# A change to a kernel

A Trainium2 kernel in raw Bass. Each change is traced through the code before it is run; then its result is given, and at the end why.

## The inputs

From the reference program:

~~~python
kernel_name = 'mk_conv_attn_hybrid_d2_conv_nchw256_r2_5ba38e'
~~~

The reference program's inputs, by name, type and shape:

~~~text
x: float32 [2, 128, 32, 32]
L0_conv_wq: float32 [128, 128]
L0_conv_bq: float32 [128]
L0_conv_wk: float32 [128, 128]
L0_conv_bk: float32 [128]
L0_conv_wv: float32 [128, 128]
L0_conv_bv: float32 [128]
L0_conv_gamma: float32 [128]
L0_conv_beta: float32 [128]
L1_attn_Wqkv: float32 [128, 3072]
L1_attn_bqkv: float32 [3072]
L1_attn_W0: float32 [1024, 128]
L1_attn_b0: float32 [128]
L1_ffn_Wr: float32 [128, 8]
L1_ffn_br: float32 [8]
L1_ffn_W1: float32 [8, 128, 256]
L1_ffn_b1: float32 [8, 256]
L1_ffn_W2: float32 [8, 256, 128]
L1_ffn_b2: float32 [8, 128]
L1_ffn_gamma: float32 [128]
L1_ffn_beta: float32 [128]
~~~

## The kernel

This version passes the check below. Parts that the changes do not touch are left out, as marked.

~~~python
from contextlib import ExitStack
import concourse.bass as bass
from concourse import mybir
F32 = mybir.dt.float32
BF16 = mybir.dt.bfloat16
F32R = mybir.dt.float32r
U32 = mybir.dt.uint32
ALU = mybir.AluOpType
ACT = mybir.ActivationFunctionType
AX_X = mybir.AxisListType.X
P = 128
NEG = -1.0e30
BIG = 3.0e38
BAND_KEYS = 362
def build(nc, t):
    x_in, out = t["x"], t["out"]
    B, C, H, W = x_in.shape
    HW = H * W
    N = B * HW
    assert C == P and W == 32 and B == 2
    GN_SIZE = C // 32
    BAND = BAND_KEYS
    KEYS = 3 * P
    BLOCKS = HW // P
    RUN = 16
    LINES = HW // RUN
    SHEARED = HW + RUN * RUN
    BUFS = 4
    D = C
    HEADS = t["L1_attn_Wqkv"].shape[1] // (3 * D)
    GROUP_AT = [0]
    for r in range(3):
        GROUP_AT.append(GROUP_AT[-1] + (HW - r + 2) // 3)
    SCORE_SCALE = float(D) ** -0.5
    TILES = HW // P
    PER_IMAGE = TILES
    E = t["L1_ffn_Wr"].shape[1]
# ... lines 38 to 54 left out
    with ctx:
        def sb(name, shape, dt=F32):
            return ctx.enter_context(nc.sbuf_tensor(name, shape, dt))
        def sem(name):
            return ctx.enter_context(nc.semaphore(name))
        ps = ctx.enter_context(nc.psum_tensor("ps", [P, 8 * 512], F32))
        def bank(n, lo=0, hi=512, rows=P):
            return ps[0:rows, n * 512 + lo:n * 512 + hi]
        def slot(n, lo=0, hi=1024):
            return ps[:, n * 1024 + lo:n * 1024 + hi]
        ident = sb("ident", [P, P])
        ident_b = sb("ident_b", [P, P], BF16)
# ... lines 67 to 70 left out
        head_sel = sb("head_sel", [9 * HEADS, HEADS, P], BF16)
# ... lines 72 to 76 left out
        NROWS = NVEC + E * FC + E
        NCOLS = NROWS + 3 * HEADS
        cols = sb("cols", [P, NCOLS])
        VEC = {n: cols[:, i:i + 1] for i, n in enumerate(
            ["L0_conv_bq", "L0_conv_bk", "L0_conv_bv", "L0_conv_gamma", "L0_conv_beta",
             "L1_attn_b0", "L1_ffn_gamma", "L1_ffn_beta"])}
        b1_all = cols[:, NVEC:NVEC + E * FC].rearrange("p (e f) -> p e f", f=FC)
        b2_all = cols[:, NVEC + E * FC:NROWS]
        bqkv = cols[:, NROWS:NCOLS].rearrange("p (j h) -> p j h", j=3)
        wqkv = sb("wqkv", [P, HEADS, 3, D])
        bqkv_q = sb("bqkv_q", [P, 3, HEADS])
        w0 = sb("w0", [P, HEADS, D])
# ... lines 89 to 92 left out
        xq = sb("xq", [P, N])
        centred = xq
        with ExitStack() as conv_only:
            conv_k_hi, conv_k_lo = (
                conv_only.enter_context(nc.sbuf_tensor(n, [P, 2, HW], F32R)) for n in ("conv_k_hi", "conv_k_lo"))
        squares = sb("squares", [P, N])
        xn = sb("xn", [P, N])
        queries_full = xq[:, 0:HW]
        vtok = sb("vtok", [P, 2, BLOCKS, C])
        conv_e = sb("conv_e", [P, 2, SHEARED])
        conv_o = conv_e[:, :, :].rearrange("p b n -> p (b n)")[:, 0:N]
        x1 = sb("x1", [P, N])
        ROWS = N // P
        mean_window = sb("mean_window", [P, 2 * ROWS - 1])
        row_sel = sb("row_sel", [ROWS, ROWS, P])
        rstd = sb("rstd", [ROWS, 2, P])
        norm_eps = sb("norm_eps", [P, 1])
        st = sb("st", [P, 64])
        bn6 = sb("bn6", [P, 6, 6])
# ... lines 112 to 117 left out
        with ExitStack() as middle:
            kT_hi, kT_lo, qT_hi, qT_lo = (
                middle.enter_context(nc.sbuf_tensor(n, [P, 2, HW], F32R)) for n in ("kT_hi", "kT_lo", "qT_hi", "qT_lo"))
        with ExitStack() as values_phase:
            t1, _, xs = (values_phase.enter_context(nc.sbuf_tensor(n, shape, F32)) for n, shape in (
# ... lines 123 to 131 left out
        precip = sb("precip", [P, BUFS])
        with ExitStack() as key_input:
            xk = key_input.enter_context(nc.sbuf_tensor("xk", [P, 2, HW], F32))
# ... lines 135 to 140 stand in the diff
        diag_junk = sb("diag_junk", [P, P])
        diag_all = sb("diag_all", [P, HEADS * 2 * TILES])
        nmax_all = sb("nmax_all", [P, HEADS * 2 * TILES])
# ... lines 144 to 148 left out
        vb = sb("vb", [P, 3, HEADS])
        vb_rest = sb("vb_rest", [P, 3, HEADS])
        vb3 = sb("vb3", [P, 3, 3, 3, HEADS], BF16)
# ... lines 152 to 164 stand in the diff
        b2sum = sb("b2sum", [P, 2])
        rt = sb("rt", [P, 12, 2, E])
# ... lines 167 to 170 left out
        hid = conv_o[:, :].rearrange("p (n f c) -> p n f c", n=2, f=FC)
        tokens_out = xv[:, :, :].rearrange("p b n -> p (b n)")
# ... lines 173 to 180 stand in the diff
        gn_stats, gn_apart, gn_square, gn_var, gn_root, gn_rstd = (sem(n) for n in (
            "gn_stats", "gn_apart", "gn_square", "gn_var", "gn_root", "gn_rstd"))
        ws_ready = [sem(f"ws_ready{b}") for b in range(2)]
        cb_ps, cb_sb = (sem(n) for n in ("cb_ps", "cb_sb"))
        k_ps, k_sb, k_lo_sb, q_ps, q_sb, q_lo_sb, v_ps, v_sb = (sem(n) for n in (
            "k_ps", "k_sb", "k_lo_sb", "q_ps", "q_sb", "q_lo_sb", "v_ps", "v_sb"))
# ... lines 187 to 195 stand in the diff
            return {n: sem(f"ln{k}_{n}") for n in (
                "mean", "centred", "square", "var", "sqrt", "rstd", "spread", "out")}
        LN = [ln_sems(k) for k in range(3)]
        k_hi, k_split, q_hi, q_full, q_split = (sem(n) for n in ("k_hi", "k_split", "q_hi", "q_full", "q_split"))
        job_ps, exp_done, tile_maxed = (sem(n) for n in ("job_ps", "exp_done", "tile_maxed"))
        bq_ready = sem("bq_ready")
        a_exp, a_sum, a3_ready, aT_ps, aT_sb = (sem(n) for n in ("a_exp", "a_sum", "a3_ready", "aT_ps", "aT_sb"))
        xv_ready = sem("xv_ready")
        ab_ps, xs_sb, xs_used = (sem(n) for n in ("ab_ps", "xs_sb", "xs_used"))
        t1_ready, t1_beta = sem("t1_ready"), sem("t1_beta")
        mb_ready, lg_ps, r_in, r_exp = (sem(n) for n in ("mb_ready", "logits_ps", "r_in", "r_exp"))
        idx_ready, w1_ready, w2_ready = sem("idx_ready"), sem("w1_ready"), sem("w2_ready")
        h_ps, h_full, h_sb, h_lo, y_ps, u_ready = (sem(n) for n in (
# ... lines 209 to 215 stand in the diff
        CHUNKS = HW // 512
        def score_bank(n):
# ... lines 218 to 220 left out
        def conv_at(step, lag):
            return step - lag if 0 <= step - lag < CONV_TILES else None
# ... lines 223 to 236 left out
        THIRDS = ((0, 22, 0), (22, 43, 2), (43, 64, 1))
        UNITS = 2 * HEADS
        SLOTS = 4
        def unit(u):
            return u // HEADS, u % HEADS
        def unit_jobs(u):
            jobs = []
# ... lines 244 to 254 stand in the diff
            return JOB_AT[job] % SLOTS
        SUMS_SLOT = (1, 0)
        block = ctx.enter_context(nc.Block())
        @block.sync
        def _(sp):
            for b in range(2):
                sp.dma_start(xq[:, b * HW:(b + 1) * HW], t["x_queries"][:, b, :]).then_inc(xq_in[b], 16)
# ... lines 262 to 267 stand in the diff
            sp.dma_start(w1[:, :, :], t["L1_ffn_W1"].rearrange("e c f -> c e f")).then_inc(ffn_in, 16)
            sp.dma_start(w2[:, :, :, :],
                         t["L1_ffn_W2"].rearrange("e (g f) c -> f e g c", f=P)).then_inc(ffn_in, 16)
            sp.dma_start(wr[:, :], t["L1_ffn_Wr"]).then_inc(ffn_in, 16)
            sp.dma_start(br[:, :], t["L1_ffn_br"].rearrange("(a e) -> a e", a=1)).then_inc(ffn_in, 16)
            of = out.rearrange("b c h w -> c b (h w)")
            for n in range(4):
                sp.wait_ge(out_ready, n + 1)
                b, half = n // 2, n % 2
                sp.dma_start(of[:, b, half * 512:(half + 1) * 512],
                             conv_o[:, n * 512:(n + 1) * 512]).then_inc(out_sem, 16)
            sp.wait_ge(out_sem, 64)
        @block.gpsimd
        def _(pool):
            g = nc.gpsimd
            count = [0]
            def step(inst):
                inst.then_inc(pool_step, 1)
                count[0] += 1
                pool.wait_ge(pool_step, count[0])
# ... lines 288 to 308 left out
            for part in range(3):
                inst = g.affine_select(out=head_sel[:, :, :], in_=head_sel[:, :, :], compare_op=ALU.not_equal,
# ... lines 311 to 314 left out
                else:
                    inst.then_inc(consts, 1)
            g.memset(probs[:, :, BAND:KEYS], 0.0).then_inc(zeroed, 1)
            g.memset(conv_e[:, :, :], 0.0).then_inc(zeroed, 1)
            pool.wait_ge(conv_w_in, 16)
            pool.wait_ge(gn_rstd, 4)
            g.tensor_scalar(conv_ws[:, 1, 1:3, :], conv_wT[:, 1:3, :], st[:, 23:24], 1.0, ALU.mult, ALU.mult)\
                .then_inc(ws_ready[1], 1)
            g.tensor_scalar(conv_ws[:, 1, 0, :], conv_wT[:, 0, :], st[:, 23:24], -1.0, ALU.mult, ALU.mult)\
# ... lines 324 to 329 stand in the diff
                    g.tensor_copy(vb3[:, :, part, copy, :], src[:, :, :]).then_inc(vb3_ready, 1)
                pool.wait_ge(vb3_ready, 3 * part + 3)
                if rest is not None:
                    step(g.tensor_tensor(rest[:, :, :], src[:, :, :], vb3[:, :, part, 0, :], ALU.subtract))
            def queries_remainder(u):
                pool.wait_ge(q_full, 3 * u + 3)
                g.tensor_tensor(qT_lo[:, u % 2, :], queries_full, qT_hi[:, u % 2, :].bitcast(F32), ALU.subtract)\
                    .then_inc(q_split, 1)
# ... lines 338 to 344 stand in the diff
                            g.tensor_copy(xv[:, image, lo:hi], xn[:, tok:tok + hi - lo]).then_inc(xv_ready, 1)
            for c in range(4):
                pool.wait_ge(xn_hi_ready, c + 1)
                at = slice(c * 512, (c + 1) * 512)
                g.tensor_tensor(xn_lo[:, at], xn[:, at], xn_hi[:, at].bitcast(F32), ALU.subtract)\
# ... lines 350 to 362 left out
        def _(act):
# ... lines 364 to 368 left out
            def load_table(function):
                n = probes[0]
                probes[0] += 1
                a.activation(table_probe[:, n:n + 1], ones[:, 0:1], function)
# ... lines 373 to 406 left out
            for s in range(CONV_STEPS):
                n = conv_at(s, LAG_T)
                if n is not None:
                    act.wait_ge(ct_ps, n + 1)
                    a.copy(probsT[:, n % BUFS, :], bank(out_bank(n), 0, KEYS)).then_inc(ct_sb, 1)
                n = conv_at(s, 0)
                if n is not None:
                    act.wait_ge(cm_sb, n + 1)
                    a.activation(probs[:, n % BUFS, 0:BAND], probs[:, n % BUFS, 0:BAND], ACT.Exp,
                                 bias=negmax[:, n % BUFS:n % BUFS + 1], scale=-1.0,
                                 accum_out=psums[:, n % BUFS:n % BUFS + 1]).then_inc(ce_sb, 1)
                n = conv_at(s, LAG_V)
                if n is not None:
# ... lines 420 to 424 left out
                    a.activation(sheared(b, i), bank(out_bank(n), KEYS, 512).rearrange("p (j r) -> p j r", r=RUN),
                                 ACT.Identity, bias=conv_b[:, 2, b:b + 1]).then_inc(cx_sb, 1)
                if s in STEP_JOB:
# ... lines 428 to 453 stand in the diff
                             ACT.Square).then_inc(LN[k]["square"], 1)
            def root(k, n, var_bank):
# ... lines 456 to 468 stand in the diff
                act.wait_ge(job_ps, JOB_AT["keys", u, 0] + 1)
                for lo, hi, j, _ in groups(1, b):
                    a.activation(kT_hi[:, u % 2, lo:hi], slot(job_slot(("keys", u, 0)), lo, hi), ACT.Identity,
                                 bias=bqkv[:, j, h:h + 1]).then_inc(k_hi, 1)
            def evacuate_queries(u):
                b, h = unit(u)
                act.wait_ge(job_ps, JOB_AT["queries", u, 0] + 1)
                if u:
                    act.wait_ge(q_split, u)
                for dst, signal in ((qT_hi[:, u % 2, :], q_hi), (queries_full, q_full)):
                    for lo, hi, j, _ in groups(0, b):
                        a.activation(dst[:, lo:hi], slot(job_slot(("queries", u, 0)), lo, hi), ACT.Identity,
                                     bias=bqkv_q[:, j, h:h + 1], scale=SCORE_SCALE).then_inc(signal, 1)
            def exponential(u, n):
# ... lines 483 to 486 left out
                a.activation(exps[:, n % 2, :], slot(job_slot(("score", u, n))), ACT.Exp,
                             bias=nmax_all[:, col:col + 1], accum_out=sum_all[:, col:col + 1]).then_inc(exp_done, 1)
            def weights_exponential(b):
                act.wait_ge(a_sum, b + 1)
                at = slice(b * HEADS * TILES, (b + 1) * HEADS * TILES)
                a.activation(a_all[:, at], a_rest[:, at], ACT.Exp).then_inc(a_exp, 1)
            def take_turned(b, n):
                if b:
                    act.wait_ge(aT_ps, 1)
                else:
                    act.wait_ge(job_ps, JOB_AT["turned", 0, 0] + 1)
# ... lines 498 to 503 stand in the diff
                        evacuate_keys(u + 1)
                    if n == 1 and u + 1 < UNITS:
                        evacuate_queries(u + 1)
# ... lines 507 to 513 stand in the diff
            load_table(ACT.Sqrt)
            def add_beta(b):
                act.wait_ge(t1_ready, 3 * b + 3)
                at = slice(b * HW, (b + 1) * HW)
                a.activation(x1[:, at], t1[:, at], ACT.Identity, bias=VEC["L1_ffn_beta"]).then_inc(t1_beta, 1)
            def round_tokens(c):
                act.wait_ge(LN[1]["out"], c + 1)
                a.copy(xn_hi[:, c * 512:(c + 1) * 512], xn[:, c * 512:(c + 1) * 512]).then_inc(xn_hi_ready, 1)
            square(1, 0)
            square(1, 1)
            root(1, 0, 2)
            add_beta(0)
            square(1, 2)
            square(1, 3)
            root(1, 1, 4)
            load_table(ACT.Exp)
            round_tokens(0)
            round_tokens(1)
            add_beta(1)
            round_tokens(2)
            round_tokens(3)
            for n, (src, e_at, col) in enumerate((
# ... lines 536 to 567 left out
        def _(pe):
# ... lines 569 to 602 left out
            def taken(kind, c):
                pe.wait_ge({"k": k_lo_sb, "q": q_lo_sb, "v": v_sb}[kind], c + 1)
# ... lines 605 to 627 left out
            for s in range(CONV_STEPS):
# ... lines 629 to 649 left out
                if n is not None:
# ... lines 651 to 662 left out
                    last.then_inc(ct_ps, 1)
                n = conv_at(s, LAG_V)
                if n is not None:
# ... lines 666 to 668 left out
                    for k in range(3):
                        last = mm(bank(out_bank(n), KEYS, 512), vtok[:, b, (i + k) % BLOCKS, :],
                                  probsT[:, n % BUFS, k * P:(k + 1) * P], start=(k == 0), stop=(k == 2))
                    last.then_inc(co_ps, 1)
                step_job(s)
                if s == 0:
# ... lines 675 to 700 stand in the diff
            def variances(k, part, n, c):
                chunks = LN_PARTS[k][part]
                pe.wait_ge(LN[k]["square"], c + 1)
                for i in range(4 * c, 4 * c + 4):
                    last = mm(bank(n, 0, P, rows=ROWS), mean_window[:, ROWS - 1 - i:2 * ROWS - 1 - i],
                              squares[:, i * P:(i + 1) * P], start=i == 4 * chunks[0],
                              stop=i == 4 * chunks[-1] + 3)
                if c == chunks[-1]:
                    last.then_inc(LN[k]["var"], 1)
            def spread(k, c, n):
                part = [c in chunks for chunks in LN_PARTS[k]].index(True)
                pe.wait_ge(LN[k]["rstd"], part + 1)
                for i in range(4 * c, 4 * c + 4):
                    last = mm(bank(n, i % 4 * P, (i % 4 + 1) * P), row_sel[:, i, :], rstd[:, part, :],
# ... lines 715 to 742 stand in the diff
                kind, u, n = JOBS[g - SLOTS]
                if kind == "score":
                    pe.wait_ge(exp_done, u * TILES + n + 1)
                elif kind == "keys":
# ... lines 747 to 752 stand in the diff
                b, h = unit(u)
                section = 1 if kind == "keys" else 0
                slot_free(JOB_AT[kind, u, 0])
                for at, n, j, tok in segments(section, b):
                    last = mm(slot(job_slot((kind, u, 0)), at, at + n), wqkv[:, h, j, :], xn[:, tok:tok + n],
                              start=True, stop=True)
                last.then_inc(job_ps, 1)
            def scores(u, tile):
# ... lines 761 to 766 left out
                for half in range(2):
                    at = slice(half * 512, (half + 1) * 512)
# ... lines 769 to 771 left out
                    last = mm(tgt, keys_lo, qT_hi[:, u % 2, at], start=False, stop=True)
                last.then_inc(job_ps, 1)
            def turn(b, n, signal):
                pe.wait_ge(a3_ready, 3 * b + 3)
                tgt = bank(n, rows=9 * HEADS).bitcast(BF16)
                for i in range(TILES):
                    last = nc.tensor.transpose(tgt[:, i * P:(i + 1) * P],
# ... lines 779 to 791 stand in the diff
                else:
                    project(kind, u)
            def value_biases(b):
                opened = set()
                for at, n, j, _ in segments(2, b):
                    first = at // 512 not in opened
                    opened.add(at // 512)
                    mm(slot(SUMS_SLOT[b], at, at + n), vbT[:, j, :], aT[:, b, at:at + n], start=first, stop=False,
                       skip_group_check=True)
            def broadcast(u):
                b, h = unit(u)
                if u >= 2:
                    pe.wait_ge(xs_sb, u - 1)
                for half in range(2):
                    last = mm(slot(2 + u % 2, half * 512, (half + 1) * 512), head_sel[:, h, :],
                              aT[:, b, half * 512:(half + 1) * 512], start=True, stop=True)
                last.then_inc(ab_ps, 1)
            def value_products(u):
                b, h = unit(u)
                pe.wait_ge(xs_sb, u + 1)
                for at, n, j, _ in segments(2, b):
                    last = mm(slot(SUMS_SLOT[b], at, at + n), fold[:, h, j, :], xs[:, u % 2, at:at + n],
                              start=False, stop=False, skip_group_check=True)
                last.then_inc(xs_used, 1)
# ... lines 816 to 822 left out
            for u in range(UNITS):
# ... lines 824 to 830 left out
                if u == 3:
                    pe.wait_ge(exp_done, UNITS * TILES)
                    turn(1, 2 * SUMS_SLOT[1], aT_ps)
                if u == 11:
                    pe.wait_ge(t1_ready, 3)
                    channel_means(1, 0, t1, "mean", 2)
                    channel_means(1, 1, t1, "mean", 3)
                if u == 14:
                    pe.wait_ge(LN[1]["centred"], 2)
                    variances(1, 0, 2, 0)
                    variances(1, 0, 2, 1)
            spread(1, 0, 2)
            spread(1, 1, 3)
            pe.wait_ge(t1_ready, 6)
            channel_means(1, 2, t1, "mean", 0)
            channel_means(1, 3, t1, "mean", 1)
            variances(1, 1, 4, 2)
            variances(1, 1, 4, 3)
            spread(1, 2, 5)
            spread(1, 3, 6)
            pe.wait_ge(ffn_in, 64)
            for c in range(4):
                pe.wait_ge(mb_ready, c + 1)
                b = c // 2
                mm(bank(2, b * E, (b + 1) * E), mbb[:, c, :], wr[:, :], start=c % 2 == 0, stop=False)
                if c % 2:
                    last = mm(bank(2, b * E, (b + 1) * E), ones[0:1, :], br[:, :], start=False, stop=True)
            last.then_inc(lg_ps, 1)
            def hidden(n):
                b, half, k = n // 4, n // 2 % 2, n % 2
# ... lines 861 to 864 left out
                at = slice((n // 2) * 512, (n // 2 + 1) * 512)
# ... lines 866 to 910 left out
        def _(dve):
            v = nc.vector
            count = [0]
            def step(inst):
                inst.then_inc(dve_step, 1)
                count[0] += 1
                dve.wait_ge(dve_step, count[0])
# ... lines 918 to 1019 left out
            channel_stats(1, 768, 896, 15)
            channel_stats(1, 896, HW, 16)
# ... lines 1022 to 1045 stand in the diff
                                ALU.subtract).then_inc(LN[k]["centred"], 1)
            def reciprocals(k, n):
                dve.wait_ge(LN[k]["sqrt"], n + 1)
                v.reciprocal(rstd[:, n, :], rstd[:, n, :]).then_inc(LN[k]["rstd"], 1)
            def normalise(k, c, spread_bank, out_to, sums=None):
                dve.wait_ge(LN[k]["spread"], c + 1)
                at = slice(c * 512, (c + 1) * 512)
                if sums is None:
                    inst = v.tensor_tensor(out_to[:, at], centred[:, at], bank(spread_bank), ALU.mult)
                else:
                    inst = v.tensor_tensor_reduce(out=out_to[:, at], in0=bank(spread_bank), in1=centred[:, at],
# ... lines 1057 to 1069 stand in the diff
                for lo, hi, j, _ in groups(1, b):
                    inst = v.scalar_tensor_tensor(kT_lo[:, u % 2, lo:hi], slot(job_slot(("keys", u, 0)), lo, hi),
                                                  bqkv[:, j, h:h + 1], kT_hi[:, u % 2, lo:hi].bitcast(F32),
                                                  ALU.add, ALU.subtract)
                inst.then_inc(k_split, 1)
            def maximum(u, tile):
                col = u * TILES + tile
                place = job_slot(("score", u, tile))
                dve.wait_ge(job_ps, JOB_AT["score", u, tile] + 1)
# ... lines 1079 to 1103 left out
            def weights_next(b, n, whole, rest):
                dve.wait_ge(a3_ready, 3 * b + n)
                step(v.tensor_tensor(by_tile(rest, b), by_tile(whole, b),
                                     a3[:, b * TILES:(b + 1) * TILES, 0, n - 1, :], ALU.subtract))
                weights_part(b, n, rest)
            keys_remainder(0)
            for u in range(UNITS):
                for n in range(TILES):
# ... lines 1112 to 1117 stand in the diff
                        weights_first(0)
                    if (u, n) == (HEADS, 6):
                        weights_next(0, 1, a_all, a_rest)
                    if (u, n) == (HEADS, 7):
                        weights_next(0, 2, a_rest, a_all)
            dve.wait_ge(xv_ready, 6)
            def scale_tokens(u):
                b, h = unit(u)
                dve.wait_ge(ab_ps, u + 1)
                if u >= 2:
                    dve.wait_ge(xs_used, u - 1)
                v.tensor_tensor(xs[:, u % 2, :], xv[:, b, :], slot(2 + u % 2), ALU.mult).then_inc(xs_sb, 1)
            def add_values(b, r):
                if r == 0:
                    dve.wait_ge(xs_used, (b + 1) * HEADS)
                lo, hi = GROUP_AT[r], GROUP_AT[r + 1]
                v.scalar_tensor_tensor(t1[:, b * HW + r:(b + 1) * HW:3], slot(SUMS_SLOT[b], lo, hi),
                                       VEC["L1_attn_b0"], x1[:, b * HW + r:(b + 1) * HW:3], ALU.add, ALU.add)\
                    .then_inc(t1_ready, 1)
            for u in range(UNITS):
# ... lines 1138 to 1143 left out
                    weights_next(1, 1, a_all, a_rest)
                    weights_next(1, 2, a_rest, a_all)
                if 9 <= u <= 11:
                    add_values(0, u - 9)
                if u in (13, 14):
                    dve.wait_ge(t1_ready, 3)
                    centre(1, u - 13, t1, u - 11)
            reciprocals(1, 0)
            for r in range(3):
                add_values(1, r)
            normalise(1, 0, 2, xn, mb[:, 0:1])
            normalise(1, 1, 3, xn, mb[:, 1:2])
            dve.wait_ge(t1_ready, 6)
            centre(1, 2, t1, 0)
            centre(1, 3, t1, 1)
            def chunk_mean(c):
                dve.wait_ge(LN[1]["out"], c + 1)
                v.tensor_scalar(mbb[:, c, :], ones[:, :], mb[:, c:c + 1], 1.0 / HW, ALU.mult, ALU.mult)\
                    .then_inc(mb_ready, 1)
            chunk_mean(0)
            chunk_mean(1)
            reciprocals(1, 1)
            normalise(1, 2, 5, xn, mb[:, 2:3])
            normalise(1, 3, 6, xn, mb[:, 3:4])
            chunk_mean(2)
            chunk_mean(3)
            def softmax_input(src, col):
                v.tensor_reduce(rs_[:, col, :], src, AX_X, ALU.max, negate=True).then_inc(r_in, 1)
            def softmax_output(n, e_at, out_at, col):
                dve.wait_ge(r_exp, n)
                step(v.reciprocal(rs_[:, col + 1, :], rs_[:, col, :]))
                for b in range(2):
                    v.tensor_scalar(rt[:, out_at, b, :], rt[:, e_at, b, :], rs_[:, col + 1, b:b + 1], None,
                                    ALU.mult).then_inc(dve_step, 1)
# ... lines 1178 to 1262 left out
def kernel(**inputs):
# ... lines 1264 to 1274 left out
    _, _, h, w = inputs["x"].shape
    hw = h * w
    place = np.arange(hw)
    of_query = (48 * (place // 16) + 49 * (place % 16)) % hw
    turned = np.empty(hw, dtype=np.int64)
# ... lines 1280 to 1290 left out
    heads = inputs["L1_attn_Wqkv"].shape[1] // (3 * 128)
    vectors = [inputs[n][None] for n in ("L0_conv_bq", "L0_conv_bk", "L0_conv_bv", "L0_conv_gamma", "L0_conv_beta",
                                         "L1_attn_b0", "L1_ffn_gamma", "L1_ffn_beta")]
# ... lines 1294 to 1299 stand in the diff
        "x_keys": inputs["x"].reshape(2, 128, hw)[:, :, of_key].transpose(1, 0, 2),
        "conv_wT": np.stack([inputs[f"L0_conv_{n}"].T for n in ("wq", "wk", "wv")], axis=1),
        "band": np.where(np.stack(pieces, axis=1), 0.0, -NEG).astype(ml_dtypes.bfloat16),
    }
    for name, a in layouts.items():
        arrays[f"laid_{name}"] = np.ascontiguousarray(a)
        tensors[name] = nc.dram_tensor(f"laid_{name}", a.shape, mybir.dt.from_np(a.dtype), kind="ExternalInput").ap()
# ... lines 1307 to 1309 left out
~~~

## The check

Each version is built for the chip and then run in the instruction-level simulator with its race detector on. The run must end, and the outputs must be finite and agree with the reference within bounds. A version can fail by a data race, a semaphore race, a deadlock, NaN or inf, wrong values, a read of memory that it has not written, or a refusal by the build. The simulator fills memory that was never written with NaN and refuses most reads of bytes that still belong to an earlier tile.

## Change 1, to the kernel above

~~~diff
--- before.py
+++ after.py
@@ -135,6 +135,7 @@
         fold = sb("fold", [P, HEADS, 3, D])
         with ExitStack() as conv_mask:
             band = conv_mask.enter_context(nc.sbuf_tensor("band_sb", [P, PER_IMAGE, BAND], BF16))
+            wvT = conv_mask.enter_context(nc.sbuf_tensor("wvT", [P, HEADS, 3, C], F32))
         xn_hi = sb("xn_hi", [P, N], F32R)
         xn_lo = sb("xn_lo", [P, N], F32R)
         exps = sb("exps", [P, 2, HW], BF16)
@@ -152,13 +153,8 @@
         vbT = sb("vbT", [9 * HEADS, 3, P], BF16)
         xv = sb("xv", [P, 2, HW])
         FOLD_BANKS = 3 * HEADS // 4
-        FOLD_AT = (5, 7, 6, 5, 7, 6)
-        def wvT(n):
-            place = xv[:, :, :].rearrange("p b n -> p (b n)") if n < 4 else \
-                vtok[:, :, :, :].rearrange("p b n c -> p (b n c)")[:, 0:N]
-            return place[:, n % 4 * 512:(n % 4 + 1) * 512]
-        def wvT_block(n):
-            return wvT(n // 4)[:, n % 4 * D:(n % 4 + 1) * D]
+        FOLD_AT = (6, 7, 1, 2, 6, 7)
+        VB_BANK = 0
         fold_flat = fold[:, :, :, :].rearrange("p h j d -> p (h j d)")
         mb = sb("mb", [P, 4])
         mbb = sb("mbb", [P, 4, P])
@@ -173,8 +169,8 @@
         xq_in, xk_in = ([sem(f"{n}_landed{b}") for b in range(2)] for n in ("xq", "xk"))
         x_in_sem = sem("x_landed")
         mask_in = sem("mask_landed")
-        conv_w_in, cols_in, wqkv_in, w0_in, ffn_in = (sem(n) for n in (
-            "conv_w_landed", "cols_landed", "wqkv_landed", "w0_landed", "ffn_landed"))
+        conv_w_in, cols_in, wqkv_in, wvT_in, w0_in, ffn_in = (sem(n) for n in (
+            "conv_w_landed", "cols_landed", "wqkv_landed", "wvT_landed", "w0_landed", "ffn_landed"))
         out_sem = sem("out_stored")
         consts, ident_made = sem("consts"), sem("ident_made")
         pool_step, dve_step = sem("pool_step"), sem("dve_step")
@@ -187,9 +183,9 @@
         zeroed, folded = sem("zeroed"), sem("folded")
         cs_ps, cg_sb, cm_sb, ce_sb, cr_sb, cn_sb, ct_ps, ct_sb, co_ps, cx_sb = (
             sem(n) for n in ("cs_ps", "cg_sb", "cm_sb", "ce_sb", "cr_sb", "cn_sb", "ct_ps", "ct_sb", "co_ps", "cx_sb"))
-        bn_eps, bn_root = (sem(n) for n in ("bn_eps", "bn_root"))
-        bn_aff, bn_relu, x1_ready = sem("bn_aff"), sem("bn_relu"), sem("x1_ready")
-        f_T_ps, f_T_sb, f_m_ps, f_m_sb = (sem(n) for n in ("fold_T_ps", "fold_T_sb", "fold_m_ps", "fold_m_sb"))
+        bn_stats, bn_root = (sem(n) for n in ("bn_stats", "bn_root"))
+        bn_aff, bn_relu, bn_scaled, x1_ready = (sem(n) for n in ("bn_aff", "bn_relu", "bn_scaled", "x1_ready"))
+        f_m_ps, f_m_sb = (sem(n) for n in ("fold_m_ps", "fold_m_sb"))
         vb3_ready, norm_consts = sem("vb3_ready"), sem("norm_consts")
         vb_ps, vb_sb, vbT_ps, vbT_sb = (sem(n) for n in ("vb_ps", "vb_sb", "vbT_ps", "vbT_sb"))
         def ln_sems(k):
@@ -209,7 +205,7 @@
             "h_ps", "h_full", "h_sb", "h_lo", "y_ps", "u_ready"))
         xn_hi_ready, xn_lo_ready = sem("xn_hi_ready"), sem("xn_lo_ready")
         out_ready = sem("out_ready")
-        LN_PARTS = [((0, 1, 2, 3),), ((0, 1), (2, 3)), ((0, 1, 2), (3,))]
+        LN_PARTS = [((0, 1), (2, 3)), ((0, 1), (2, 3)), ((0, 1, 2), (3,))]
         CONV_TILES = N // P
         LAG_T, LAG_V = 2, 3
         CONV_STEPS = CONV_TILES + LAG_V
@@ -244,11 +240,12 @@
             for n in range(TILES):
                 if n == 1 and u + 1 < UNITS:
                     jobs += [("keys", u + 1, 0), ("queries", u + 1, 0)]
-                if (u, n) == TURN_AT:
-                    jobs.append(("turned", 0, 0))
+                for kind, at in EXTRA_AT.items():
+                    if at == (u, n):
+                        jobs.append((kind, 0, 0))
                 jobs.append(("score", u, n))
             return jobs
-        TURN_AT = (HEADS + 1, 4)
+        EXTRA_AT = {"spread": (0, 4), "biases": (1, 4), "turned": (HEADS + 1, 4)}
         JOBS = [("queries", 0, 0), ("keys", 0, 0)] + [job for u in range(UNITS) for job in unit_jobs(u)]
         JOB_AT = {job: g for g, job in enumerate(JOBS)}
         def job_slot(job):
@@ -262,6 +259,7 @@
                 sp.dma_start(xk[:, b, :], t["x_keys"][:, b, :]).then_inc(xk_in[b], 16)
             sp.wait_ge(xq_in[1], 16)
             sp.dma_start(wqkv[:, :, :, :], t["qkv_weights"]).then_inc(wqkv_in, 16)
+            sp.dma_start(wvT[:, :, :, :], t["qkv_weights_T"]).then_inc(wvT_in, 16)
             sp.dma_start(w0[:, :, :], t["L1_attn_W0"].rearrange("(d h) c -> d h c", h=HEADS)).then_inc(w0_in, 16)
             sp.dma_start(x[:, :].rearrange("p (b n) -> p b n", b=2), x_in.rearrange("b c h w -> c b (h w)"))\
                 .then_inc(x_in_sem, 16)
@@ -324,6 +322,11 @@
                 .then_inc(ws_ready[1], 1)
             pool.wait_ge(cols_in, 16)
             g.tensor_scalar(bqkv_q[:, :, :], bqkv[:, :, :], SCORE_SCALE, None, ALU.mult).then_inc(bq_ready, 1)
+            pool.wait_ge(bn_aff, 1)
+            pool.wait_ge(folded, 2)
+            for lo, hi, _ in THIRDS:
+                third = conv_e[:, 1, lo * RUN:hi * RUN]
+                g.tensor_scalar(third, third, st[:, 30:31], st[:, 31:32], ALU.mult, ALU.add).then_inc(bn_scaled, 1)
             pool.wait_ge(vb_sb, 1)
             for part, (src, rest) in enumerate(((vb, vb_rest), (vb_rest, vb), (vb, None))):
                 for copy in range(3):
@@ -338,7 +341,6 @@
             for u in range(UNITS):
                 queries_remainder(u)
                 if u == 1:
-                    pool.wait_ge(f_m_ps, FOLD_BANKS)
                     pool.wait_ge(LN[0]["out"], 4)
                     for image in range(2):
                         for lo, hi, _, tok in groups(2, image):
@@ -428,26 +430,22 @@
                     if STEP_JOB[s] == ("k", CHUNKS):
                         act.wait_ge(cb_sb, 6)
                     take_job(*STEP_JOB[s])
-            load_table(ACT.Sqrt)
-            def take_transposed(first, end):
-                for n in range(first, end):
-                    act.wait_ge(f_T_ps, n + 1)
-                    a.copy(wvT(n), bank(n)).then_inc(f_T_sb, 1)
-            def take_folded(first, end):
-                for n in range(first, end):
-                    act.wait_ge(f_m_ps, n + 1)
-                    a.copy(fold_flat[:, n * 512:(n + 1) * 512], bank(FOLD_AT[n])).then_inc(f_m_sb, 1)
-            take_transposed(0, 2)
-            act.wait_ge(bn_eps, 1)
-            a.activation(st[:, 26:27], st[:, 26:27], ACT.Sqrt).then_inc(bn_root, 1)
-            take_transposed(2, 4)
+                if s == CONV_TILES:
+                    load_table(ACT.Sqrt)
+            def take_folded(n):
+                act.wait_ge(f_m_ps, n + 1)
+                a.copy(fold_flat[:, n * 512:(n + 1) * 512], bank(FOLD_AT[n])).then_inc(f_m_sb, 1)
+            take_folded(0)
+            take_folded(1)
+            act.wait_ge(bn_stats, 1)
+            a.activation(st[:, 26:27], st[:, 25:26], ACT.Sqrt, bias=norm_eps[:, :]).then_inc(bn_root, 1)
             act.wait_ge(bn_aff, 1)
             act.wait_ge(folded, 2)
-            for b in range(2):
-                for lo, hi, _ in THIRDS:
-                    a.activation(conv_e[:, b, lo * RUN:hi * RUN], conv_e[:, b, lo * RUN:hi * RUN], ACT.Relu,
-                                 scale=st[:, 30:31], bias=st[:, 31:32]).then_inc(bn_relu, 1)
-            take_transposed(4, FOLD_BANKS)
+            for lo, hi, _ in THIRDS:
+                third = conv_e[:, 0, lo * RUN:hi * RUN]
+                a.activation(third, third, ACT.Relu, scale=st[:, 30:31], bias=st[:, 31:32]).then_inc(bn_relu, 1)
+            take_folded(2)
+            take_folded(3)
             def square(k, c):
                 act.wait_ge(LN[k]["centred"], c + 1)
                 a.activation(squares[:, c * 512:(c + 1) * 512], centred[:, c * 512:(c + 1) * 512],
@@ -456,13 +454,14 @@
                 act.wait_ge(LN[k]["var"], n + 1)
                 a.activation(rstd[:, n, :], bank(var_bank, 0, P, rows=ROWS), ACT.Sqrt, bias=norm_eps[0:ROWS, :])\
                     .then_inc(LN[k]["sqrt"], 1)
-            for c in range(4):
-                square(0, c)
-            take_folded(0, 2)
             act.wait_ge(norm_consts, 3)
-            root(0, 0, 4)
+            square(0, 0)
+            square(0, 1)
+            root(0, 0, 7)
+            square(0, 2)
+            square(0, 3)
+            root(0, 1, 0)
             load_table(ACT.Exp)
-            take_folded(2, FOLD_BANKS)
             act.wait_ge(bq_ready, 1)
             def evacuate_keys(u):
                 b, h = unit(u)
@@ -498,6 +497,8 @@
                 a.copy(aT[:, b, :], bank(n, rows=9 * HEADS).bitcast(BF16)[:, 0:HW]).then_inc(aT_sb, 1)
             evacuate_queries(0)
             evacuate_keys(0)
+            take_folded(4)
+            take_folded(5)
             for u in range(UNITS):
                 for n in range(TILES):
                     if n == 0 and u + 1 < UNITS:
@@ -507,7 +508,7 @@
                     exponential(u, n)
                     if (u, n) == (HEADS, 4):
                         weights_exponential(0)
-                    if (u, n) == TURN_AT:
+                    if (u, n) == EXTRA_AT["turned"]:
                         take_turned(0, 2 * job_slot(("turned", 0, 0)))
             weights_exponential(1)
             take_turned(1, 2 * SUMS_SLOT[1])
@@ -675,26 +676,24 @@
                     pe.wait_ge(ws_ready[1], 2)
                     for j in (1, 0, 2):
                         mean_shift(1, j)
-            pe.wait_ge(wqkv_in, 16)
-            pe.wait_ge(cx_sb, N // P)
-            for n in range(3 * HEADS):
-                last = nc.tensor.transpose(bank(n // 4, n % 4 * D, (n % 4 + 1) * D), wqkv[:, n // 3, n % 3, :],
-                                           ident[:, :])
-                if n % 4 == 3:
-                    last.then_inc(f_T_ps, 1)
             pe.wait_ge(w0_in, 16)
+            pe.wait_ge(cols_in, 16)
+            pe.wait_ge(cm_sb, CONV_TILES)
             for h in range(HEADS):
-                last = mm(bank(6, 3 * h, 3 * h + 3), w0[:, h, :], bqkv[:, :, h], start=True, stop=True)
+                last = mm(bank(VB_BANK, 3 * h, 3 * h + 3), w0[:, h, :], bqkv[:, :, h], start=True, stop=True)
             last.then_inc(vb_ps, 1)
             def fold_products(n):
-                if n == 2:
-                    pe.wait_ge(vb_sb, 1)
-                elif n > 2:
-                    pe.wait_ge(f_m_sb, n - 2)
+                if n >= 4:
+                    pe.wait_ge(f_m_sb, n - 3)
                 for m in range(4 * n, 4 * n + 4):
-                    last = mm(bank(FOLD_AT[n], m % 4 * D, (m % 4 + 1) * D), wvT_block(m), w0[:, m // 3, :],
+                    last = mm(bank(FOLD_AT[n], m % 4 * D, (m % 4 + 1) * D), wvT[:, m // 3, m % 3, :], w0[:, m // 3, :],
                               start=True, stop=True)
                 last.then_inc(f_m_ps, 1)
+            pe.wait_ge(wvT_in, 16)
+            for job in (("q", 2 * CHUNKS - 1), ("v", 2 * CHUNKS - 1)):
+                taken(*job)
+            for n in range(4):
+                fold_products(n)
             def channel_means(k, c, source, name, n):
                 mm(bank(n), mean_w[:, :], source[:, c * 512:(c + 1) * 512], start=True, stop=True)\
                     .then_inc(LN[k][name], 1)
@@ -715,28 +714,24 @@
                               start=True, stop=True)
                 last.then_inc(LN[k]["spread"], 1)
             pe.wait_ge(norm_consts, 3)
-            for c in range(4):
-                pe.wait_ge(x1_ready, 3 * (c // 2 + 1))
-                pe.wait_ge(f_T_sb, c + 1)
-                channel_means(0, c, x1, "mean", c)
-            pe.wait_ge(f_T_sb, FOLD_BANKS)
-            fold_products(0)
-            fold_products(1)
-            for c in range(4):
-                variances(0, 0, 4, c)
-            fold_products(2)
-            fold_products(3)
-            pe.wait_ge(LN[0]["centred"], 4)
-            for c in range(4):
-                spread(0, c, c)
-            fold_products(4)
-            fold_products(5)
-            pe.wait_ge(vb3_ready, 9)
-            for j in range(3):
-                last = nc.tensor.transpose(bank(4, rows=9 * HEADS).bitcast(BF16)[:, j * P:(j + 1) * P],
-                                           vb3[:, j, :, :, :].rearrange("p q a h -> p (q a h)"), ident_b[:, :])
-            last.then_inc(vbT_ps, 1)
-            pe.wait_ge(LN[0]["out"], 4)
+            pe.wait_ge(cx_sb, CONV_TILES)
+            pe.wait_ge(x1_ready, 3)
+            channel_means(0, 0, x1, "mean", 3)
+            channel_means(0, 1, x1, "mean", 4)
+            pe.wait_ge(x1_ready, 6)
+            channel_means(0, 2, x1, "mean", 5)
+            pe.wait_ge(f_m_sb, 1)
+            channel_means(0, 3, x1, "mean", 6)
+            pe.wait_ge(f_m_sb, 2)
+            variances(0, 0, 7, 0)
+            variances(0, 0, 7, 1)
+            pe.wait_ge(vb_sb, 1)
+            variances(0, 1, 0, 2)
+            variances(0, 1, 0, 3)
+            pe.wait_ge(LN[0]["centred"], 2)
+            spread(0, 0, 3)
+            spread(0, 1, 4)
+            pe.wait_ge(LN[0]["sqrt"], 2)
             def slot_free(g):
                 if g < SLOTS:
                     return
@@ -747,6 +742,10 @@
                     pe.wait_ge(k_split, u + 1)
                 elif kind == "queries":
                     pe.wait_ge(q_full, 3 * u + 3)
+                elif kind == "spread":
+                    pe.wait_ge(LN[0]["out"], 4)
+                elif kind == "biases":
+                    pe.wait_ge(vbT_sb, 1)
                 else:
                     pe.wait_ge(aT_sb, 1)
             def project(kind, u):
@@ -779,13 +778,41 @@
                                                a3[:, b * TILES + i, :, :, :].rearrange("p q a h -> p (q a h)"),
                                                ident_b[:, :])
                 last.then_inc(signal, 1)
+            def spread_rest(n):
+                spread(0, 2, n)
+                for i in range(12, 16):
+                    last = mm(bank(n + 1, i % 4 * P, (i % 4 + 1) * P), row_sel[:, i, :], rstd[:, 1, :],
+                              start=True, stop=True)
+                last.then_inc(job_ps, 1)
+            def turn_biases(n):
+                pe.wait_ge(vb3_ready, 9)
+                for j in range(3):
+                    last = nc.tensor.transpose(bank(n, rows=9 * HEADS).bitcast(BF16)[:, j * P:(j + 1) * P],
+                                               vb3[:, j, :, :, :].rearrange("p q a h -> p (q a h)"), ident_b[:, :])
+                last.then_inc(job_ps, 1)
+            pe.wait_ge(wqkv_in, 16)
+            pe.wait_ge(LN[0]["out"], 1)
+            pe.wait_ge(f_m_sb, 3)
             project("queries", 0)
+            pe.wait_ge(LN[0]["out"], 2)
+            pe.wait_ge(f_m_sb, 4)
             project("keys", 0)
-            pe.wait_ge(f_m_sb, FOLD_BANKS)
-            pe.wait_ge(vbT_sb, 1)
-            for kind, u, n in JOBS[2:]:
+            pe.wait_ge(LN[0]["centred"], 4)
+            fold_products(4)
+            fold_products(5)
+            for g, (kind, u, n) in enumerate(JOBS):
+                if g < 2:
+                    continue
+                if g == SLOTS - 1:
+                    pe.wait_ge(f_m_sb, FOLD_BANKS)
                 if kind == "score":
                     scores(u, n)
+                elif kind == "spread":
+                    slot_free(g)
+                    spread_rest(2 * (g % SLOTS))
+                elif kind == "biases":
+                    slot_free(g)
+                    turn_biases(2 * (g % SLOTS))
                 elif kind == "turned":
                     slot_free(JOB_AT[kind, u, n])
                     turn(0, 2 * job_slot((kind, u, n)), job_ps)
@@ -1022,24 +1049,29 @@
             fold_sheared(1)
             channel_stats(1, 0, 256, 16)
             dve.wait_ge(dve_step, count[0])
-            step(v.bn_aggr(st[:, 24:26], bn6[:, :, :]))
-            v.tensor_scalar(st[:, 26:27], st[:, 25:26], 1e-5, None, ALU.add).then_inc(bn_eps, 1)
+            v.bn_aggr(st[:, 24:26], bn6[:, :, :]).then_inc(bn_stats, 1)
+            dve.wait_ge(bn_stats, 1)
+            step(v.tensor_scalar(st[:, 27:28], st[:, 24:25], -1.0, None, ALU.mult))
             dve.wait_ge(bn_root, 1)
-            step(v.reciprocal(st[:, 26:27], st[:, 26:27]))
-            step(v.tensor_tensor(st[:, 30:31], st[:, 26:27], VEC["L0_conv_gamma"], ALU.mult))
-            step(v.tensor_tensor(st[:, 27:28], st[:, 24:25], st[:, 30:31], ALU.mult))
-            v.tensor_tensor(st[:, 31:32], VEC["L0_conv_beta"], st[:, 27:28], ALU.subtract).then_inc(bn_aff, 1)
+            step(v.reciprocal(st[:, 28:29], st[:, 26:27]))
+            step(v.tensor_tensor(st[:, 30:31], st[:, 28:29], VEC["L0_conv_gamma"], ALU.mult))
+            v.scalar_tensor_tensor(st[:, 31:32], st[:, 30:31], st[:, 27:28], VEC["L0_conv_beta"], ALU.mult, ALU.add)\
+                .then_inc(bn_aff, 1)
             dve.wait_ge(vb_ps, 1)
-            v.tensor_copy(vb[:, :, :], bank(6, 0, 3 * HEADS).rearrange("p (h j) -> p j h", j=3)).then_inc(vb_sb, 1)
+            v.tensor_copy(vb[:, :, :], bank(VB_BANK, 0, 3 * HEADS).rearrange("p (h j) -> p j h", j=3)).then_inc(vb_sb, 1)
             dve.wait_ge(x_in_sem, 16)
             for b in range(2):
                 for n, (lo, hi, first) in enumerate(THIRDS):
                     x_at, x1_at = (whole[:, b * HW:(b + 1) * HW].rearrange("p (j r) -> p j r", r=RUN)[:, first::3, :]
                                    for whole in (x, x1))
-                    dve.wait_ge(bn_relu, 3 * b + n + 1)
-                    v.tensor_tensor(x1_at, x_at,
-                                    conv_e[:, b, lo * RUN:hi * RUN].rearrange("p (j r) -> p j r", r=RUN),
-                                    ALU.add).then_inc(x1_ready, 1)
+                    third = conv_e[:, b, lo * RUN:hi * RUN].rearrange("p (j r) -> p j r", r=RUN)
+                    if b == 0:
+                        dve.wait_ge(bn_relu, n + 1)
+                        inst = v.tensor_tensor(x1_at, x_at, third, ALU.add)
+                    else:
+                        dve.wait_ge(bn_scaled, n + 1)
+                        inst = v.scalar_tensor_tensor(x1_at, third, 0.0, x_at, ALU.max, ALU.add)
+                    inst.then_inc(x1_ready, 1)
             def centre(k, c, source, n):
                 dve.wait_ge(LN[k]["mean"], c + 1)
                 v.tensor_tensor(centred[:, c * 512:(c + 1) * 512], source[:, c * 512:(c + 1) * 512], bank(n),
@@ -1057,13 +1089,15 @@
                                                   scale=1.0, scalar=0.0, op0=ALU.mult, op1=ALU.add, accum_out=sums)
                 inst.then_inc(LN[k]["out"], 1)
             for c in range(4):
-                centre(0, c, x1, c)
+                centre(0, c, x1, 3 + c)
             reciprocals(0, 0)
-            for c in range(4):
-                normalise(0, c, c, xn)
-            dve.wait_ge(vbT_ps, 1)
-            v.tensor_copy(vbT[:, :, :], bank(4, rows=9 * HEADS).bitcast(BF16)[:, 0:3 * P]
-                          .rearrange("k (j p) -> k j p", j=3)).then_inc(vbT_sb, 1)
+            normalise(0, 0, 3, xn)
+            normalise(0, 1, 4, xn)
+            reciprocals(0, 1)
+            def turned_biases(n):
+                dve.wait_ge(job_ps, JOB_AT["biases", 0, 0] + 1)
+                v.tensor_copy(vbT[:, :, :], bank(n, rows=9 * HEADS).bitcast(BF16)[:, 0:3 * P]
+                              .rearrange("k (j p) -> k j p", j=3)).then_inc(vbT_sb, 1)
             def keys_remainder(u):
                 b, h = unit(u)
                 dve.wait_ge(k_hi, 3 * u + 3)
@@ -1112,6 +1146,13 @@
                     if n == 1 and u + 1 < UNITS:
                         keys_remainder(u + 1)
                     maximum(u, n)
+                    if (u, n) == EXTRA_AT["spread"]:
+                        dve.wait_ge(job_ps, JOB_AT["spread", 0, 0] + 1)
+                        place = 2 * job_slot(("spread", 0, 0))
+                        normalise(0, 2, place, xn)
+                        normalise(0, 3, place + 1, xn)
+                    if (u, n) == EXTRA_AT["biases"]:
+                        turned_biases(2 * job_slot(("biases", 0, 0)))
                     if (u, n) == (HEADS, 3):
                         weights_input(0)
                     if (u, n) == (HEADS, 5):
@@ -1294,6 +1335,7 @@
     vectors += [inputs["L1_ffn_b1"].reshape(-1, 128), inputs["L1_ffn_b2"],
                 inputs["L1_attn_bqkv"].reshape(3, 128, heads).transpose(0, 2, 1).reshape(-1, 128)]
     layouts = {
+        "qkv_weights_T": inputs["L1_attn_Wqkv"].reshape(128, 3, 128, heads).transpose(2, 3, 1, 0),
         "qkv_weights": inputs["L1_attn_Wqkv"].reshape(128, 3, 128, heads).transpose(0, 3, 1, 2),
         "columns": np.concatenate(vectors).T,
         "x_queries": inputs["x"].reshape(2, 128, hw)[:, :, of_query].transpose(1, 0, 2),
~~~

### Trace

1. Hunks in order.
 - `wvT` becomes an SBUF tensor [P, 8, 3, 128] F32 (12288 bytes per partition) in the `conv_mask` scope with `band`.
 - `FOLD_AT` becomes (6,7,1,2,6,7), and `VB_BANK` is 0.
 - New semaphores are `wvT_in`, `bn_stats` and `bn_scaled`; `f_T_*` and `bn_eps` go.
 - `LN_PARTS[0]` splits into ((0,1),(2,3)).
 - `EXTRA_AT` puts jobs "spread" at (0,4), "biases" at (1,4) and "turned" at (HEADS+1,4).
 - SP loads `wvT`.
 - Pool scales image 1 of `conv_e`, and loses one `f_m_ps` wait.
 - ACT loads the Sqrt table early; folds, relu, squares and roots are reordered.
 - PE drops the transposes; folds, means (banks 3 to 6), variances (banks 7, 0) and spreads (banks 3, 4) are rearranged. The job loop gains `spread_rest` and `turn_biases`.
 - DVE gets new batch-norm arithmetic, and `normalise(0, 2..3)` and `turned_biases` move into the score loop.
 - The host supplies `qkv_weights_T`.

2. Sizes. `FOLD_AT` has six entries and `FOLD_BANKS = 3 * HEADS // 4`, so HEADS = 8, UNITS = 16, TILES = 8. `wvT[:, m // 3, m % 3, :]` for m = 0..23 covers h = 0..7, j = 0..2. The host array transposed by (2, 3, 1, 0) has shape (128 d, heads, 3, 128 c), which matches [P, HEADS, 3, C].

3. Does later data overwrite `wvT` while PE still reads it? Its scope closes before `xn_hi`, `xn_lo` and `exps` are allocated. `band` is 8*362*2 = 5792 bytes, so `wvT` spans 5792 to 18080 of that region if the allocations are packed, reaching into `exps` at 16384. The first `exps` write is `exponential(0,0)`, after ACT's `take_folded(5)`, which waits for `f_m_ps` 6. The last reading matmul has completed then. That closes it; the whole SBUF total cannot be formed.

4. Batch norm. `bn_aggr` increments `bn_stats`; ACT waits for 1, then takes Sqrt of `st[:, 25:26]` with `bias=norm_eps[:, :]`. DVE negates the mean to column 27, waits `bn_root`, takes the reciprocal into 28, and forms 30 = rstd*gamma and 31 = scale*(-mean)+beta. The arithmetic is right and the waits between the steps are printed. ACT reads `norm_eps` before its own `act.wait_ge(norm_consts, 3)`. Whether an earlier wait already orders that read depends on the lines that write `norm_eps`, which are left out. This stays open, not a finding.

5. Image 1: Pool waits `bn_aff` and `folded` 2, scales three thirds and increments `bn_scaled`. DVE waits n+1 and computes max(third, 0) + x. One scalar immediate and two SBUF tensors are legal. `x1_ready` reaches 6.

6. PSUM before the jobs. Folds 0..3 go to banks 6, 7, 1, 2. Means 0..2 go to banks 3, 4, 5, and mean 3 goes to bank 6 after `f_m_sb` 1. Variance part 0 goes to bank 7 after `f_m_sb` 2; part 1 goes to bank 0 after `vb_sb` 1. Spreads 0 and 1 overwrite banks 3 and 4 after `centred` 2. Each reuse names the reader's semaphore.

7. Could the two variance parts block? ACT does squares 0, 1, root 0, squares 2, 3, root 1. PE does variances 0, 1 (`var` 1), then 2, 3 (`var` 2). DVE centres all four first, then waits `sqrt` 1. `reciprocals(0, 0)` sets `rstd` 1, PE issues spread 0 and 1 so that `LN[0]["spread"]` is 2, and DVE normalises chunks 0 and 1. `reciprocals(0, 1)` gives `rstd` 2. No cycle here.

8. First jobs. Queries 0 take slot 0 (banks 0, 1): `sqrt` 2 and `f_m_sb` 3 free them. Keys 0 take slot 1 (banks 2, 3): `f_m_sb` 4 and `out` 1 free them. Is `out` 1 enough for the tokens read by queries 0? `segments` is left out, so the token range is not checkable; keys wait for `out` 2. Score (0,0) takes slot 2, with banks 4 and 5 released by `out` 2 and `centred` 4. Slot 3 waits for all six folds.

9. Job numbers: score(0,0) 2, keys 1 is 3, queries 1 is 4, scores (0,1..3) 5, 6, 7, spread 8, score(0,4) 9. Spread 8 uses slot 0, last held by job 4, and `slot_free(8)` waits `q_full` 6. ACT's `evacuate_queries(1)` at (0,1) supplies it. So PE reaches `spread_rest(0)`.

10. Inside `spread_rest`, `spread(0, 2, n)` waits `rstd` 2 (part 1, satisfied) and ends with `last.then_inc(LN[k]["spread"], 1)`, so that semaphore goes 2 to 3. Chunk 3's four matmuls to bank 1 are issued by hand, and their end is `last.then_inc(job_ps, 1)`. They do not touch `LN[0]["spread"]`.

11. On DVE after `maximum(0, 4)`: `dve.wait_ge(job_ps, JOB_AT["spread", 0, 0] + 1)` passes at 9. `normalise(0, 2, place, xn)` waits spread >= 3 and runs. `normalise(0, 3, place + 1, xn)` begins with the unaltered line `dve.wait_ge(LN[k]["spread"], c + 1)`, i.e. >= 4. Does anything else raise it? The calls for k = 0 are spread(0,0), spread(0,1) and spread(0,2); the spreads for k = 1 use `ln1_spread`. The value stays 3.

12. DVE is therefore stopped at unit 0, tile 4. The fourth `out` never comes. Pool's `pool.wait_ge(LN[0]["out"], 4)` at u = 1 stays unmet. PE's later job in slot 0 also waits: job 12 is score(0,7), and `slot_free(12)` sees the "spread" job and waits `out` 4. The stop is permanent on every schedule.

13. Remaining: "biases" is job 19, in slot 3. Its reader `turned_biases` waits `job_ps` 20, and the slot's next user waits `vbT_sb` 1; this is coherent. `vb3_ready` 9 depends on `vb_sb`, satisfied earlier.

14. Ranking: the `norm_eps` order and the query tokens rest on unseen lines. The spread count is certain from printed lines: three increments against a wait for four. The forecast is a hang at the second moved normalise, with DVE stuck and PE and Pool waiting behind it.

Verdict before the run: it deadlocks (chance of passing: 4 in 100).

### Result

The version failed with a data race.

~~~text
RaceCondition: Single-core race (core 0)
WRITE(xq) without proper synchronization with prior op READ(xq) which is DVE instruction #138, but this WRITE is only synchronized with DVE instructions through #137.
Prior Instruction I-3370 : DVE TensorTensor wait:S[ln0_spread]>=2 out=[dt.float32@xn_set+512:[[2048, 128], [1, 512]]] in=[dt.float32@xq_set+512:[[2048, 128], [1, 512]], dt.float32@ps_set+2048:[[4096, 128], [1, 512]]] op=AluOpType.mult  update:S[ln0_out]++1
Current Instruction I-435 : ACT Activation out=[dt.float32@xq_set+342:[[2048, 128], [1, 341]]] in=[dt.float32@ps_set+342:[[4096, 128], [1, 341]], dt.float32@bqkv_q_set+8:[[24, 128], [1, 1]], 0.08838834764831845, 0] func=ActivationFunctionType.Identity  update:S[q_full]++1
~~~

## Trying a fix

The prior read is DVE's `normalise(0, 1, 4, xn)`: after `ln0_spread` 2 it reads `centred[:, 512:1024]`. The write is ACT's second `queries_full` group, columns 342 to 682. Both names are views of `xq`, so 512 to 682 collide. ACT waits only for `job_ps`, and PE issues queries 0 after the change's `pe.wait_ge(LN[0]["out"], 1)`, which covers chunk 0 alone; formerly PE waited for 4. Step 8 weighed tokens, not this alias. ACT must have `out` 2 before the write; waiting there leaves PE's early projection intact. Chunks 2 and 3 lie above `queries_full`. Steps 10 to 12 also hold: `ln0_spread` stops at 3 while chunk 3 waits for 4. DVE's preceding `job_ps` wait already covers those matmuls, so that unmatched wait must go.

~~~diff
--- before.py
+++ after.py
@@ -475,4 +475,6 @@
                 if u:
                     act.wait_ge(q_split, u)
+                else:
+                    act.wait_ge(LN[0]["out"], 2)
                 for dst, signal in ((qT_hi[:, u % 2, :], q_hi), (queries_full, q_full)):
                     for lo, hi, j, _ in groups(0, b):
@@ -1081,5 +1083,6 @@
                 v.reciprocal(rstd[:, n, :], rstd[:, n, :]).then_inc(LN[k]["rstd"], 1)
             def normalise(k, c, spread_bank, out_to, sums=None):
-                dve.wait_ge(LN[k]["spread"], c + 1)
+                if (k, c) != (0, 3):
+                    dve.wait_ge(LN[k]["spread"], c + 1)
                 at = slice(c * 512, (c + 1) * 512)
                 if sums is None:
~~~

ACT's write now follows both normalises that read columns 0 to 1023. They need only `rstd` 1 and spreads issued before queries 0, so the new wait closes no cycle. Chunk 3 is ordered by `job_ps` 9, raised by its last matmul, and `out` 4 then frees slot 0 and Pool. No space or count is added. The remaining risk is a fault later in the score loop or in left-out lines, which the early stop hid. Chance of passing: 85 in 100.

The patched version failed with a data race.

~~~text
PsumBankConflict: PSUM bank conflict (core 0): PE WRITE(ps) and the earlier DVE READ(ps) both use PSUM bank 2, partitions 0-31, and nothing orders them: the earlier instruction is DVE instruction #577 and engine PE is only synchronized with DVE instructions through #573. Two engines may not access one 2048-byte PSUM bank within the same 32-partition quadrant at the same time, reads included and whether or not their bytes overlap (here partitions 0-127 on DVE and 0-127 on PE): the bank is one single-ported RAM per partition and the hardware does not arbitrate. On trn2 the NEFF runs to completion and NRT reports TRAINIUM_NC_ERROR_TYPE_PSUM_COLLISION (NRT_EXEC_COMPLETED_WITH_ERR, code 1004), a colliding read can return corrupted data and a colliding Activation or DVE write is mostly dropped; measured for every pairing of a PE write, an Activation read or write and a DVE read or write in one block, clean across quadrants and across banks. Order the two with a semaphore wait, or put them on different banks. (neuron-cc's scheduler fences such pairs, in a pass concourse does not run; Tile s
~~~

### A second try, on top of the first

The first message is gone and the run gets past both repaired places; an end-of-loop fault now shows. The text is cut at "Tile s" and prints no instructions, so the attribution is likely, not certain. Formerly 161 jobs ended with score(15, 4) as slot 1's last, job 157. "spread" and "biases" make 163, so job 161, score(15, 6), is its last. Slot 1 holds banks 2 and 3, which `value_biases(0)` rewrites as `SUMS_SLOT[0]`. A left-out wait likely still covers tile 4, through DVE #573, while #577 reads tile 6. `broadcast(0)` has the same slip: slot 2's last job moved from tile 5 to tile 7. PE must therefore wait for `exp_done` of all scores once, before either; this also serves the other slots.

~~~diff
--- before.py
+++ after.py
@@ -821,4 +821,5 @@
                 else:
                     project(kind, u)
+            pe.wait_ge(exp_done, UNITS * TILES)
             def value_biases(b):
                 opened = set()
~~~

PE has issued every score before this wait, and neither ACT's exponentials nor DVE's maxima need the value phase, so it adds no cycle. Slots 0 to 3 are then free whatever the job count modulo 4, provided `exponential` waits for all DVE reads of its tile, as slot reuse already requires. The count 128 is the final one and already appears at u = 3. The risk is that bank 2 was reached from another, left-out place. Chance of passing: 85 in 100.

The patched version passed the check.

The run confirms the three edits together; none was tested alone, and the patched version was not run on a chip. The patch cures the faults and keeps the early projection and both moved jobs. That #577 reads score(15, 6), and that a left-out wait covers tile 4, were guesses at left-out lines. By the recount `value_biases(0)` needs only tile 6, so the full wait gives up its overlap with tile 7. It also makes the `exp_done` wait at u = 3 redundant.

## Why change 1 failed

The rule comes from the Trainium skill's architecture page: engines run in parallel, and unsynchronised access to the same memory is a real hazard. Before the change, `pe.wait_ge(LN[0]["out"], 4)` before `project("queries", 0)` protected the aliased columns.

The spread wait falls under a plainer rule: a wait must not ask for more increments than are issued.

The third fault falls under the Trainium skill's PSUM rule that two engines must be kept off one bank and quadrant at once. That its order hung on job numbers modulo `SLOTS` is the likely reading, since the old wait is left out.

On a chip. It has no ordering for the `xq` pair either; DVE may finish first, since a projection and three activations into `qT_hi` come between, but that margin is not run.

The trace in hindsight. Step 8 went wrong. It asked "Is `out` 1 enough for the tokens read by queries 0?" and examined only the PSUM slots and the `xn` tokens. It did not ask what the ACT evacuation of that job overwrites. The printed lines `centred = xq`, `queries_full = xq[:, 0:HW]` and `for dst, signal in ((qT_hi[:, u % 2, :], q_hi), (queries_full, q_full))` show the overlap with chunk 1.

The spread count of steps 10 to 12 holds on the code. That hang was not seen in a run: the race came first, and the first try mended both at once. Step 14 ranked by certainty and overlooked that `evacuate_queries(0)` precedes tile 4.

Steps 9 and 13 numbered the new jobs rightly, but stopped at the start of the list. Two more jobs also move every later job, and with them the score tiles that last hold each slot before the value phase takes the banks.

To carry over. When a change lowers a semaphore count that a later stage waits for, list every buffer that stage overwrites on each engine, aliases of one tensor included, and check that the remaining count, or another wait on the way to that write, covers the last reader of each. When it adds jobs to a rotation of slots, recount also who holds each slot at the end, where a later phase takes the slots over.
